# A change to a kernel

A Trainium2 kernel in raw Bass. Each change is traced through the code before it is run; then its result is given, and at the end why.

## The inputs

From the reference program:

~~~python
kernel_name = 'mk_vit_tower_d2_tok_img4096_r4_d197e6'
~~~

The reference program's inputs, by name, type and shape:

~~~text
x: float32 [32, 64, 64, 2]
L0_tok_A_abslog: float32 [64, 64]
L0_tok_A_phase: float32 [64, 64]
L0_attn_Wq: float32 [1024, 1024]
L0_attn_Wk: float32 [1024, 1024]
L0_attn_Wv: float32 [1024, 1024]
L0_attn_Wo: float32 [1024, 1024]
L0_ffn_w_idx: int32 [1024, 1024]
L0_ffn_absmax: float32 [16384]
L0_ffn_bias: float32 [1024]
L1_attn_W_in: float32 [4096, 1024]
L1_attn_conv_w: float32 [2048, 4]
L1_attn_conv_b: float32 [2048]
L1_attn_Wx: float32 [96, 2048]
L1_attn_dt_ln_w: float32 [64]
L1_attn_b_ln_w: float32 [16]
L1_attn_c_ln_w: float32 [16]
L1_attn_Wdt: float32 [2048, 64]
L1_attn_dt_bias: float32 [2048]
L1_attn_A: float32 [2048, 16]
L1_attn_D_param: float32 [2048]
L1_attn_W_out: float32 [1024, 2048]
L1_ffn_W_base: float32 [1024, 1024]
L1_ffn_b_base: float32 [1024]
L1_ffn_W_router: float32 [8, 1024]
L1_ffn_A: float32 [8, 16, 1024]
L1_ffn_B: float32 [8, 1024, 16]
~~~

## The kernel

This version passes the check below. Parts that the changes do not touch are left out, as marked.

~~~python
from contextlib import ExitStack
import numpy as np
import concourse.bass as bass
from concourse import mybir
F32 = mybir.dt.float32
F32R = mybir.dt.float32r
BF16 = mybir.dt.bfloat16
I32 = mybir.dt.int32
ALU = mybir.AluOpType
ACT = mybir.ActivationFunctionType
AXX = mybir.AxisListType.X
P = 128
NSEQ, S, E = 32, 64, 1024
NMODE = 64
KC = E // P
NB = 8
NBLK = NSEQ // NB
T = NB * S
DI = 2048
DC = DI // P
NST, RDT, TAPS = 16, 64, 4
PRM = RDT + 2 * NST
NEXP, RANK = 8, 16
LORA_SCALE = 2.0
PI = float(np.pi)
# ... lines 26 to 29 left out
QKV0, WO0, FFN0, WIN0, GATE0, WOUT0, LA0, LB0, BASE0, NSTRIP = 0, 24, 32, 40, 56, 72, 88, 89, 90, 98
RAW = 2
SPL = 4
AHEAD = 3
G = NST // 2
NQ = NST // 4
XT = T // P
RING = 3
CCOL = {}
def constants():
    cols, at = [], 0
    def put(name, a):
        nonlocal at
        a = np.asarray(a, np.float32).reshape(P, -1)
        CCOL[name] = (at, a.shape[1])
        at += a.shape[1]
        cols.append(a)
# ... lines 47 to 53 left out
    ang = np.tile(np.repeat(ang, 2, axis=0), (2, 1))
# ... lines 55 to 70 left out
    put("t32", np.tile(np.arange(32), (P, 1)))
    put("t32x32", np.tile(32 * np.arange(32), (P, 1)))
# ... lines 73 to 76 left out
    put("tie", np.tile(np.tile(np.arange(NEXP, 0, -1), T // P), (P, 1)))
    return np.concatenate(cols, 1)
CONST_ARRAY = constants()
NCONST = CONST_ARRAY.shape[1]
TURN_HI, TURN_LO = 6.28125, 2 * PI - 6.28125
PI_IN = 3.1415925
LN_EXP = "natural_log_exp_and_others"
ROUND = 12582912.0
TAB_SIN, TAB_A, TAB_E, TAB_STEPS = [8, 16, 24, 32], 47, 49, 75
def bf16_parts(x):
    parts, rest = [], np.float32(x)
    for _ in range(3):
        bits = int(rest.view(np.uint32))
        top = np.uint32((bits + 0x7FFF + ((bits >> 16) & 1)) & 0xFFFF0000).view(np.float32)
        parts.append(float(top))
        rest = np.float32(rest - top)
    assert float(rest) == 0.0
    return parts
def code_parts(code):
    return [(n, p) for n, p in enumerate(bf16_parts(code)) if p != 0.0]
CODES = [(i, c) for i, c in enumerate(NF4) if c != 0.0]
MASKS = 6
HALF = KC * P // 2
def strip_use(i0, jj, n):
    return i0 // n + jj * (4 // n)
class Own:
    def __init__(self, eng, sem, start=0):
        self.eng, self.sem, self.start, self.n = eng, sem, start, 0
    def link(self, ins):
        self.n += 1
        ins.then_inc(self.sem, 1)
        self.eng.wait_ge(self.sem, self.start + self.n)
def tower(nc, ins, out, nblk=NBLK, stop=9):
    with ExitStack() as ctx:
        def sem(name):
            return ctx.enter_context(nc.semaphore(name))
        def sb(name, shape, dt=F32, c=ctx):
            return c.enter_context(nc.sbuf_tensor("sb_" + name, shape, dt))
        h0 = nc.dram_tensor("h_after_tok", [NBLK, P, KC, T], F32, kind="Internal").ap()
        w_ffn = nc.dram_tensor("w_ffn_dequantized", [KC, P, KC * P], F32, kind="Internal").ap()
        gates = nc.dram_tensor("gates", [NBLK, DC, P, T], F32, kind="Internal").ap()
# ... lines 118 to 124 left out
        def C(name, a=0, n=None):
            c0, w = CCOL[name]
            return cst[:, c0 + a:c0 + (w if n is None else a + n)]
# ... lines 128 to 151 left out
        raw = sb("raw", [P, RAW, KC, P])
        wh = sb("wh", [P, SPL, KC, P], F32R)
        wl = sb("wl", [P, SPL, KC, P], F32R)
# ... lines 155 to 157 left out
            xh = sb("xh", [P, KC, T], F32R, c)
            xl = sb("xl", [P, KC, T], F32R, c)
# ... lines 160 to 201 left out
            du = sb("du", [P, T], F32, c)
            spt = sb("spt", [P, 2, T], F32, c)
            dlt = sb("dlt", [P, 2, T], F32, c)
# ... lines 205 to 209 left out
        psg = ctx.enter_context(nc.psum_tensor("psg", [P, 4, 512], F32))
        psx = ctx.enter_context(nc.psum_tensor("psx", [P, 4, 512], F32))
# ... lines 212 to 228 left out
        s_raw = [sem(f"s_raw{n}") for n in range(RAW)]
        s_wh, s_wl, s_strip = sem("s_wh"), sem("s_wl"), sem("s_strip")
        s_h = sem("s_h")
        s_out = sem("s_out")
        s_upd = sem("s_upd")
        s_mean, s_xc, s_sq, s_squ = sem("s_mean"), sem("s_xc"), sem("s_sq"), sem("s_squ")
        s_r0, s_xh, s_xl = sem("s_r0"), sem("s_xh"), sem("s_xl")
# ... lines 236 to 248 left out
        s_bt, s_dgB = sem("s_bt"), sem("s_dgB")
        s_tr, s_duT, s_ur = sem("s_tr"), sem("s_duT"), sem("s_ur")
        s_hst, s_hld = sem("s_hst"), sem("s_hld")
        s_part, s_fin = sem("s_part"), sem("s_fin")
        s_fx = sem("s_fx")
        s_settle = sem("s_settle")
        s_own = {n: sem(f"s_own_{n}") for n in ("norm", "soft", "conv", "scale", "prm", "sp", "y", "route")}
        s_dm, s_sp, s_sp1, s_sp2, s_dlt = sem("s_dm"), sem("s_sp"), sem("s_sp1"), sem("s_sp2"), sem("s_dlt")
# ... lines 257 to 262 left out
            "s_rout", "s_w16", "s_wTm", "s_wT", "s_hw", "s_hwh", "s_hwl"))
        s_rex = sem("s_rex")
        s_lora = sem("s_lora")
        CR_STRIP, CR_WL, CR_UPD, CR_CONV, CR_U, CR_GT = 1, 2, 4, 4, 2, 4
        CR_F, CR_MK = 2, 16
        CR_DM, CR_DLT, CR_SCAN, CR_Y = 2, 1, 2, 2
        block = ctx.enter_context(nc.Block())
        LNU = 4 * KC
        SCALES = 3 + 2 * KC
        def strip_done(b, i):
            return b * NSTRIP + i + 1 + CR_STRIP
        def settle(eng):
            eng.sem_inc(s_settle, 1)
        def loop(eng, n):
            settle(eng)
            return eng.Fori(0, n)
        def filter_tables_act(act):
            for t in range(4):
                act.wait_ge(s_tab, TAB_SIN[t])
                act.activation(tab[:, t, :, :], tab[:, t, :, :], ACT.Sin, bias=0.0).then_inc(s_tabA, 1)
            act.wait_ge(s_tab, TAB_A)
            act.activation(gco[:, 0:2, :], gco[:, 0:2, :], ACT.Sin).then_inc(s_tabA, 1)
            act.wait_ge(s_tab, TAB_E)
            act.activation(etab[:, :, :, :], etab[:, :, :, :], ACT.Exp).then_inc(s_tabA, 1)
            act.activation(gco[:, 2, :], mode[:, 0, :], ACT.Exp).then_inc(s_tabA, 1)
        @block.sync
        def _(sp):
# ... lines 290 to 299 left out
            def load_dq(m, q):
                sp.dma_start(dqi[:, q, :], ins["w_idx"][m, :, q * HALF:(q + 1) * HALF]).then_inc(s_dqi[q], 16)
                sp.dma_start(dqa[:, q, :], ins["absmax"][m, :, q * HALF:(q + 1) * HALF]).then_inc(s_dqi[q], 16)
            def store_dq(m, q):
                sp.wait_ge(s_dq, m * 2 + q + 1)
                sp.dma_start(w_ffn[m, :, q * HALF:(q + 1) * HALF], dqw[:, q, :]).then_inc(s_dqw[q], 16)
# ... lines 306 to 318 left out
            sp.wait_ge(s_h0, 16 * NBLK)
            def strips(b, i0, n4, src, s0):
                with loop(sp, n4) as jj:
                    for q in range(4):
                        i = i0 + q
                        sp.wait_ge(s_wl, b * NSTRIP + jj * 4 + (i - RAW) + 1 + CR_WL)
                        sp.dma_start(raw[:, i % RAW, :, :].rearrange("p k c -> p (k c)"), src[jj * 4 + (s0 + q)]
                                     ).then_inc(s_raw[i % RAW], 16)
            for b in range(nblk):
                if b == 0:
                    sp.dma_start(u[:, 0:KC, :], h0[0]).then_inc(s_h, 16)
                if stop >= 2:
                    strips(b, QKV0, 6, ins["w"], 0)
                    strips(b, WO0, 2, ins["w"], WO0)
                if stop >= 3:
                    strips(b, FFN0, 2, w_ffn, 0)
                if stop >= 4:
# ... lines 336 to 339 left out
                    for q in range(2):
                        sp.dma_start(wdt[:, q, :], ins["wdt"][q]).then_inc(s_wdt[q], 16)
                    strips(b, GATE0, 4, ins["w"], GATE0 - KC)
                    for i in range(WOUT0, WOUT0 + 4):
                        sp.wait_ge(s_wl, b * NSTRIP + i - RAW + 1 + CR_WL)
                        sp.dma_start(raw[:, i % RAW, :, :].rearrange("p k c -> p (k c)"), ins["w"][i - KC]
                                     ).then_inc(s_raw[i % RAW], 16)
                    for q in range(2):
                        sp.wait_ge(s_gst[q], b * (16 * (DC // 2)) + 16 * (DC // 2) + 16)
                        sp.wait_ge(s_bc[q], b * (NST // 2) + NST // 2)
                    settle(sp)
                    for m in range(DC):
# ... lines 352 to 355 left out
                        if m < DC - 2:
                            sp.wait_ge(s_dm, b * DC + m + 1 + CR_DM)
                            sp.dma_start(wdt[:, q, :], ins["wdt"][m + 2]).then_inc(s_wdt[q], 16)
                    sp.wait_ge(s_p, b * DC * G + DC * G)
                    settle(sp)
# ... lines 361 to 365 left out
                if stop >= 5:
                    for i in range(LA0, NSTRIP):
                        sp.wait_ge(s_wl, b * NSTRIP + i - RAW + 1 + CR_WL)
                        sp.dma_start(raw[:, i % RAW, :, :].rearrange("p k c -> p (k c)"), ins["w"][i - KC]
                                     ).then_inc(s_raw[i % RAW], 16)
                done = {1: 0, 2: 8, 3: 16, 4: 24, 5: 40}[min(stop, 5)]
                if stop >= 2:
                    sp.wait_ge(s_upd, b * 40 + done + CR_UPD)
                else:
                    sp.wait_ge(s_h, 16 * b + 16)
                sp.dma_start(out[b], h[:, :, :]).then_inc(s_out, 16)
            sp.wait_ge(s_out, nblk * 16 + 16)
        @block.gpsimd
        def _(pool):
            pool.sem_inc(s_out, 16)
            pool.wait_ge(s_tab, TAB_A)
            for n, (_, code) in enumerate(CODES):
                for part, value in code_parts(code):
                    ins_ = pool.tensor_scalar(dg[:, n, part, :], C("ident"), value, None, ALU.mult)
            ins_.then_inc(s_dg, 1)
            pool.wait_ge(s_tab, TAB_STEPS)
            with pool.Fori(0, S // 2) as jj:
                for q in range(2):
                    f = jj * 2 + q
                    pool.wait_ge(s_px, f + 1)
                    pool.tensor_tensor(kmul[:, q, :, :].rearrange("p k (a b) -> p (k a) b", a=4),
                                       tab[:, 3, bass.ds(f, 1), :].rearrange("p o a -> p (o a)").unsqueeze(2).to_broadcast([P, 32, 32]),
                                       tab[:, 1, bass.ds(f, 1), :].to_broadcast([P, 32, 32]), ALU.mult).then_inc(s_py, 1)
            def split(b, i0, jj=0):
                i = b * NSTRIP + jj * 4 + i0
                pool.wait_ge(s_wh, i + 1)
                pool.tensor_tensor(wl[:, i0 % SPL, :, :], raw[:, i0 % RAW, :, :],
                                   wh[:, i0 % SPL, :, :].bitcast(F32), ALU.subtract).then_inc(s_wl, 1)
            def splits(b, i0, i1):
                for i in range(i0, i1):
                    split(b, i)
            def split_loop(b, i0, n4):
                with loop(pool, n4) as jj:
                    for q in range(4):
                        split(b, i0 + q, jj)
            pool.wait_ge(s_h0, 16 * NBLK)
            pool.sem_inc(s_wl, CR_WL)
            for b in range(nblk):
# ... lines 409 to 413 left out
                if stop >= 4:
                    split_loop(b, WIN0, 8)
                    splits(b, WOUT0, WOUT0 + AHEAD)
                    for q in range(2):
                        pool.wait_ge(s_bc[q], b * (NST // 2) + NST // 2)
                        pool.wait_ge(s_gst[q], b * (16 * (DC // 2)) + 16 * (DC // 2) + 16)
                    settle(pool)
# ... lines 421 to 433 left out
        def _(act):
            A = act.activation
# ... lines 436 to 439 left out
            with act.Fori(0, KC) as jj:
                for q in range(2):
                    act.wait_ge(s_dqi[q], jj * 32 + 32)
                    act.wait_ge(s_mk, jj * 30 + q * 15 + 1)
                    A(dqf[:, q, :], dqi[:, q, :], ACT.Copy).then_inc(s_dqf, 1)
                    for c in range(4):
                        f = jj * 8 + q * 4 + c
                        act.wait_ge(s_filt, f + 1 + CR_F)
                        A(hT[:, :, :, bass.ds(f, 1)].rearrange("p k c o -> p k (c o)"),
                          psg[:, c % 2, 0:KC * NSEQ].rearrange("p (k c) -> p k c", k=KC), ACT.Copy).then_inc(s_hT, 1)
            def split(b, i0, jj=0):
                act.wait_ge(s_raw[i0 % RAW], 16 * (b * (NSTRIP // RAW) + strip_use(i0, jj, RAW) + 1))
                if i0 < 4:
                    act.wait_ge(s_strip, b * NSTRIP + CR_STRIP)
                else:
                    act.wait_ge(s_strip, strip_done(b, jj * 4 + (i0 - SPL)))
                A(wh[:, i0 % SPL, :, :], raw[:, i0 % RAW, :, :], ACT.Copy).then_inc(s_wh, 1)
            def norm(b, L):
                for k in range(KC):
                    act.wait_ge(s_xc, b * LNU + L * KC + k + 1)
                    if L == 0 and b >= 1:
                        act.wait_ge(s_strip, strip_done(b - 1, NSTRIP - 1))
                    A(xh[:, k, :], xc[:, k, :], ACT.Copy).then_inc(s_xh, 1)
                    if k >= 2:
                        act.wait_ge(s_squ, b * LNU + L * KC + k - 1)
                    A(sq[:, k % 2, :], xc[:, k, :], ACT.Square).then_inc(s_sq, 1)
                act.wait_ge(s_squ, b * LNU + L * KC + KC)
                own = Own(act, s_act, b * U_ACT + min(L, 3) + L // 3)
                own.link(A(tA[:, :], psx[:, 1, :], ACT.Ln, bias=C("eps_ln")))
                A(tB[:, :], tA[:, :], ACT.Exp, scale=-0.5).then_inc(s_r0, 1)
            U_ACT = 4 + 1
            act.wait_ge(s_h0, 16 * NBLK)
            for b in range(nblk):
# ... lines 473 to 517 left out
                if stop >= 4:
# ... lines 519 to 527 left out
                    def soft(m):
                        x = psg[:, 2, :]
                        dt_bias = conv[:, m, TAPS + 1:TAPS + 2]
                        at = b * 3 * DC + 3 * m
                        act.wait_ge(s_dlt, b * DC + m + CR_DLT)
                        act.wait_ge(s_dm, b * DC + m + 1 + CR_DM)
                        A(spt[:, 0, :], x, ACT.Abs, bias=dt_bias).then_inc(s_sp, 1)
                        A(dlt[:, m % 2, :], x, ACT.Relu, bias=dt_bias).then_inc(s_sp, 1)
                        act.wait_ge(s_sp, at + 2)
                        A(x, spt[:, 0, :], ACT.Exp, scale=-1.0).then_inc(s_sp, 1)
                        act.wait_ge(s_sp, at + 3)
                        A(spt[:, 1, :], x, ACT.Identity, bias=C("one")).then_inc(s_sp1, 1)
                        act.wait_ge(s_sp1, b * DC + m + 1)
                        A(spt[:, 0, :], spt[:, 1, :], ACT.Ln).then_inc(s_sp2, 1)
                    def transposed(m):
                        act.wait_ge(s_tr, b * DC + m + 1)
                        if m >= 2:
                            act.wait_ge(s_ur, b * DC * G + (m - 1) * G)
                        A(duT[:, m % 2, :], psg[:, 3, :], ACT.Copy).then_inc(s_duT, 1)
                    def diagonal(m):
                        act.wait_ge(s_y, b * DC + m - 1 + CR_Y)
                        A(dgD[:, m % 2, :], C("ident"), ACT.Copy, scale=conv[:, m, TAPS + 2:TAPS + 3]).then_inc(s_dgD, 1)
                    def parts(m):
                        act.wait_ge(s_acc, b * DC * NQ + m * NQ + NQ)
                        if m >= 1:
                            act.wait_ge(s_fin, b * DC + m)
                        for r in range(2):
                            ins_ = A(twin[:, r, :], psg[:, r, :], ACT.Copy)
                        ins_.then_inc(s_part, 1)
                    def decay(m, k):
                        act.wait_ge(s_dlt, b * DC + m + 1 + CR_DLT)
                        if m * NQ + k >= RING:
                            act.wait_ge(s_scan, b * DC * G + m * G + 2 * k + 2 - 2 * RING + CR_SCAN)
                        for n in range(4):
                            ins_ = A(dA[:, (m * NQ + k) % RING, :, n, 1:S], dlt[:, m % 2, :].rearrange("p (b s) -> p b s", b=NB)[:, :, 1:S],
                                     ACT.Exp, scale=a_sb[:, m * NST + 4 * k + n:m * NST + 4 * k + n + 1])
                        ins_.then_inc(s_dA, 1)
                    def prm_square():
                        act.wait_ge(s_prm, 2 * b + 1)
                        A(sq[0:PRM, 0, :], psx[0:PRM, 0, :], ACT.Square).then_inc(s_prms, 1)
                    def prm_root():
                        act.wait_ge(s_prm, 2 * b + 2)
                        own = Own(act, s_act, b * U_ACT + 3)
                        own.link(A(tA[0:PRM, :], psx[0:PRM, 1, :], ACT.Ln, bias=C("eps_rms")[0:PRM, :]))
                        A(tB[0:PRM, :], tA[0:PRM, :], ACT.Exp, scale=-0.5).then_inc(s_prmA, 1)
                    def prm_high():
                        act.wait_ge(s_xs, b + 1)
                        A(xsh[0:PRM, :], xs[0:PRM, :], ACT.Copy).then_inc(s_xsh, 1)
                    def spread_even(k):
                        act.wait_ge(s_hst, 16 * b + 16)
                        for n in (4 * k, 4 * k + 2):
                            act.wait_ge(s_bcm, b * NST + n + 1)
                            A((cb_lo, cb_hi)[n // 8][:, n // 4 % 2, :, n % 4, :],
                              psx[:, n % 4, :].rearrange("p (b s) -> p b s", b=NB), ACT.Copy).then_inc(s_bc[0], 1)
                    for m in range(DC):
# ... lines 583 to 589 left out
                        if m == 0:
                            A(pick[0:PRM, :, :], C("ident", RDT + NST, NST)[0:PRM, :].unsqueeze(2).to_broadcast([PRM, NST, P]),
                              ACT.Copy).then_inc(s_pick, 1)
                        if m == 1:
                            prm_square()
# ... lines 595 to 603 left out
                            soft(0)
                        if m == 9:
                            diagonal(0)
                        if m == 11:
                            transposed(0)
                    act.preload_act_table_set(LN_EXP)
                    act.wait_ge(s_z, b + 1)
                    decay(0, 0)
                    decay(0, 1)
                    for m in range(DC):
# ... lines 614 to 617 left out
                            parts(m - 1)
                        decay(m, 3)
                        if m < DC - 1:
                            diagonal(m + 1)
                            decay(m + 1, 0)
                            transposed(m + 1)
                            decay(m + 1, 1)
                    parts(DC - 1)
                    act.wait_ge(s_y, (b + 1) * DC + CR_Y)
                    for m in range(DC):
                        A(yh[:, m, :], u[:, m, :], ACT.Copy).then_inc(s_yh, 1)
                    if stop >= 5:
                        with loop(act, 4) as jj:
# ... lines 631 to 635 left out
                if stop >= 5:
# ... lines 637 to 640 left out
                    act.wait_ge(s_wTm, b + 1)
                    A(wT[:, :], psx[:, 1, :], ACT.Copy).then_inc(s_wT, 1)
                    act.wait_ge(s_hw, b + 1)
                    A(hwh[:, :], wT[:, :], ACT.Copy).then_inc(s_hwh, 1)
                    for i in range(BASE0 + 2, NSTRIP):
                        split(b, i)
        @block.tensor
        def _(pe):
# ... lines 649 to 668 left out
                        ins_.then_inc(s_filt, 1)
            def strip(b, i0, jj, bank, X, Xl, start=True, stop_=True, k0=0):
                pe.wait_ge(s_wl, b * NSTRIP + jj * 4 + i0 + 1 + CR_WL)
                s_ = i0 % SPL
                n = 0
                for w_, x_ in ((wh, X), (wl, X), (wh, Xl)):
                    for k in range(KC):
                        ins_ = mm(psg[:, bank, :], w_[:, s_, k, :], x_[:, k0 + k, :],
                                  start=start and n == 0, stop=stop_ and n == 3 * KC - 1)
                        n += 1
                return ins_.then_inc(s_strip, 1)
            def normed(b, L):
                return (lambda k: pe.wait_ge(s_xh, b * LNU + L * KC + k + 1),
                        lambda k: pe.wait_ge(s_xl, b * LNU + L * KC + k + 1))
            def stat(b, L, k):
                pe.wait_ge(s_sq, b * LNU + L * KC + k + 1)
                mm(psx[:, 1, :], C("mean"), sq[:, k % 2, :], start=(k == 0), stop=(k == KC - 1)).then_inc(s_squ, 1)
            def strip_pair(b, i0, jj, banks, X, Xl, ready, one_chunk=False, L=None):
                for s in range(2):
                    pe.wait_ge(s_wl, b * NSTRIP + jj * 4 + i0 + s + 1 + CR_WL)
                    for k in range(KC):
                        kk = k + (KC * s if one_chunk else 0)
                        if s == 0 or one_chunk:
                            ready[0](kk)
                        for n, w_ in enumerate((wh, wl)):
                            mm(psg[:, banks[s], :], w_[:, (i0 + s) % SPL, k, :], X[:, kk, :],
                               start=(k == 0 and n == 0 and not (one_chunk and s)), stop=False)
                        if s == 0 and L is not None:
                            stat(b, L, k)
                for s in range(2):
                    for k in range(KC):
                        kk = k + (KC * s if one_chunk else 0)
                        if s == 0 or one_chunk:
                            ready[1](kk)
                        ins_ = mm(psg[:, banks[s], :], wh[:, (i0 + s) % SPL, k, :], Xl[:, kk, :],
                                  start=False, stop=(k == KC - 1 and not (one_chunk and not s)))
                    ins_.then_inc(s_strip, 1)
            def first_mean(b):
                pe.wait_ge(s_h, 16 * b + 16)
                for k in range(KC):
                    ins_ = mm(psx[:, 0, :], C("mean"), u[:, k, :], start=(k == 0), stop=(k == KC - 1))
                ins_.then_inc(s_mean, 1)
            def norm(b, L):
                pe.wait_ge(s_hs, (3 * b + L) * (KC + 1))
                mm(psx[:, 0, :], C("mean"), hs[:, :], start=True, stop=True).then_inc(s_mean, 1)
            def upd(b, n):
                pe.wait_ge(s_upd, b * 40 + n + CR_UPD)
            def out_loop(b, i0, p, X, Xl, ready=None, L=None):
                for jj in range(2):
                    for q in range(4):
                        if ready and q < 2 and jj == 0:
                            if q == 0:
                                upd(b, 8 * p + 1 - 3)
                                strip_pair(b, i0, 0, (0, 1), X, Xl, ready, L=L)
                            continue
                        upd(b, 8 * p + jj * 4 + q - 3)
                        strip(b, i0 + q, jj, q, X, Xl)
            for b in range(nblk):
                if stop >= 2:
                    if b == 0:
                        first_mean(0)
                    for j in range(KC + 1):
                        if j < KC:
                            if j >= 1:
                                pe.wait_ge(s_qk, b * 16 + 2 * j - 1)
                                strip(b, 3 * j, 0, 0, xh, xl)
                            else:
                                strip_pair(b, 0, 0, (0, 1), xh, xl, normed(b, 0), L=0)
                        if j >= 1:
                            pe.wait_ge(s_prob, b * KC + j)
                            for t in range(4):
# ... lines 740 to 787 left out
                if stop >= 4:
# ... lines 789 to 796 left out
                    def tokens(a, i):
                        return a.rearrange("p (j t e) -> p j t e", j=2, e=2)[:, i // 2, :, i % 2]
                    def delta(m):
                        if m >= 1:
                            pe.wait_ge(s_dlt, b * DC + m + CR_DLT)
                        if m >= 3:
                            pe.wait_ge(s_y, b * DC + m - 2 + CR_Y)
                        pe.wait_ge(s_wdt[m % 2], 16 * (b * (DC // 2) + m // 2 + 1))
                        mm(psg[:, 2, :], wdt[:, m % 2, :], xs[0:RDT, :], start=True, stop=True).then_inc(s_dm, 1)
                    def transposes(m):
                        pe.wait_ge(s_dlt, b * DC + m + 1 + CR_DLT)
                        if m == 0:
                            pe.wait_ge(s_dgB, b + 1)
                        else:
                            pe.wait_ge(s_duT, b * DC + m)
                        for i in range(XT):
                            ins_ = pe.transpose(psg[:, 3, i * P:(i + 1) * P], tokens(du[:, :], i), C("ident"))
                        ins_.then_inc(s_tr, 1)
# ... lines 815 to 827 left out
                    def sums(m, k, half):
                        if half == 0:
                            if k == 0 and m >= 1:
                                pe.wait_ge(s_part, b * DC + m)
                            pe.wait_ge(s_p, b * DC * G + m * G + 2 * k + 2)
                            settle(pe)
# ... lines 834 to 840 left out
                            ins_.then_inc(s_acc, 1)
                    def finals(m, busy):
                        if busy:
                            pe.wait_ge(s_dlt, b * DC + m + 3 + CR_DLT)
                        pe.wait_ge(s_dgD, b * DC + m + 1)
                        mm(psg[:, 2, :], dgD[:, m % 2, :], u[:, m, :], start=True, stop=False)
                        pe.wait_ge(s_part, b * DC + m + 1)
                        for r in range(2):
                            ins_ = mm(psg[64 * r:64 * r + 64, 2, :], C("fold"), twin[:, r, :], start=False, stop=True)
                        ins_.then_inc(s_fin, 1)
                    def sums_due(step):
                        if step >= 0:
                            m, at = step // G, step % G
                            sums(m, at // 2, at % 2)
                    def prm_sums():
                        for m in range(DC):
                            pe.wait_ge(s_u, b * DC + m + 1 + CR_U)
                            ins_ = mm(psx[0:PRM, 0, :], wxT[:, m, :], u[:, m, :], start=(m == 0), stop=(m == DC - 1))
                        ins_.then_inc(s_prm, 1)
                    def prm_means():
                        pe.wait_ge(s_prms, b + 1)
                        mm(psx[0:PRM, 1, :], C("rms", 0, PRM)[0:PRM, :], sq[0:PRM, 0, :], start=True, stop=True).then_inc(s_prm, 1)
                    def b_columns():
                        pe.wait_ge(s_xsl, b + 1)
                        for i in range(XT):
                            ins_ = pe.transpose(psg[:, 3, i * PRM:(i + 1) * PRM], tokens(xs[0:PRM, :], i),
                                                C("ident", 0, PRM)[0:PRM, :])
                        ins_.then_inc(s_bt, 1)
                    def c_rows(k):
                        if k == 0:
                            pe.wait_ge(s_pick, b + 1)
                        for n in range(4 * k, 4 * k + 4):
                            if n >= 4:
                                pe.wait_ge(s_bc[n % 2], b * (NST // 2) + (n - 4) // 2 + 1)
                            mm(psx[:, n % 4, :], pick[0:PRM, n, :], xsh[0:PRM, :], start=True, stop=False)
                            mm(psx[:, n % 4, :], pick[0:PRM, n, :], xsl[0:PRM, :], start=False, stop=True).then_inc(s_bcm, 1)
# ... lines 877 to 897 left out
                    for m in range(DC):
                        for g in range(G):
# ... lines 900 to 903 left out
                            if g == G - 1 and m < DC - 2:
                                delta(m + 2)
                            sums_due(m * G + g - 3)
                            if g == 4 and m >= 1:
                                finals(m - 1, m < DC - 1)
                            if g == 5 and m < DC - 1:
                                transposes(m + 1)
                    for step in range(DC * G - 3, DC * G):
                        sums_due(step)
                    pe.wait_ge(s_y, b * DC + DC - 1 + CR_Y)
# ... lines 914 to 924 left out
                if stop >= 5:
                    norm(b, 3)
                    pe.wait_ge(s_wl, b * NSTRIP + LA0 + 1 + CR_WL)
                    for k in range(KC):
                        pe.wait_ge(s_xh, b * LNU + 3 * KC + k + 1)
                        for n, w_ in enumerate((wh, wl)):
                            mm(psg[:, 0, :], w_[:, LA0 % SPL, k, :], xh[:, k, :], start=(k == 0 and n == 0), stop=False)
                        stat(b, 3, k)
                    settle(pe)
                    for t in range(T // P):
# ... lines 935 to 937 left out
                    ins_.then_inc(s_rout, 1)
                    for k in range(KC):
                        pe.wait_ge(s_xl, b * LNU + 3 * KC + k + 1)
                        ins_ = mm(psg[:, 0, :], wh[:, LA0 % SPL, k, :], xl[:, k, :], start=False, stop=(k == KC - 1))
                    ins_.then_inc(s_strip, 1)
                    pe.wait_ge(s_rstd, b + 1)
                    for t in range(T // P):
# ... lines 945 to 950 left out
                    pe.wait_ge(s_hwl, b + 1)
                    pe.wait_ge(s_wl, b * NSTRIP + LB0 + 1 + CR_WL)
                    for m in range(KC):
                        if m >= 4:
                            upd(b, 24 + m - 3)
                        for n, (w_, x_) in enumerate(((wh, hwh), (wl, hwh), (wh, hwl))):
                            ins_ = mm(psg[:, (m + 1) % 4, :], w_[:, LB0 % SPL, m, :], x_[:, :], start=(n == 0), stop=(n == 2))
                        ins_.then_inc(s_lora if m < KC - 1 else s_strip, 1)
                    if b + 1 < nblk:
                        first_mean(b + 1)
# ... lines 961 to 964 left out
        def _(v):
# ... lines 966 to 987 left out
            def reduce_turns(dst, ang, tmp, cols):
                own.link(ts(tmp, ang, 1.0 / (2 * PI), C("phase", cols, 1), ALU.mult, ALU.add))
                own.link(ts(tmp, tmp, ROUND, None, ALU.add))
                own.link(ts(tmp, tmp, ROUND, None, ALU.subtract))
                own.link(stt(dst, tmp, -TURN_HI, ang, ALU.mult, ALU.add))
                own.link(stt(dst, tmp, -TURN_LO, dst, ALU.mult, ALU.add))
                own.link(ts(dst, dst, C("phase_rad", cols, 1), None, ALU.add))
                own.link(ts(dst, dst, PI_IN, -PI_IN, ALU.min, ALU.max))
# ... lines 996 to 1071 left out
            def newton(own, var, eps, r0, tmp, r):
                own.link(stt(tmp, var, eps, r0, ALU.add, ALU.mult))
                own.link(tt(tmp, tmp, r0, ALU.mult))
                own.link(ts(tmp, tmp, -0.5, 1.5, ALU.mult, ALU.add))
                own.link(tt(r, r0, tmp, ALU.mult))
            def centre(b, L, k):
                x = u if L == 0 else h
                tt(xc[:, k, :], x[:, k, :], psx[:, 0, :], ALU.subtract).then_inc(s_xc, 1)
            def norm(b, L):
                def low(k):
                    v.wait_ge(s_xh, b * LNU + L * KC + k + 1)
                    tt(xl[:, k, :], xc[:, k, :], xh[:, k, :].bitcast(F32), ALU.subtract).then_inc(s_xl, 1)
                if L == 0 and b >= 1:
                    for k in range(KC):
                        low(k)
                else:
                    v.wait_ge(s_mean, 4 * b + L + 1)
                    for k in range(KC):
                        centre(b, L, k)
                        if k >= 2:
                            low(k - 2)
                    low(KC - 2)
                    low(KC - 1)
                v.wait_ge(s_r0, 4 * b + L + 1)
                newton(Own(v, s_own["norm"], b * 16 + L * 4), psx[:, 1, :], C("eps_ln"), tB[:, :], tA[:, :], rstd[:, :])
                if L == 0:
                    r = rstd[:, :].rearrange("p (b s) -> p b s", b=NB)
                    own = Own(v, s_own["scale"], b * SCALES)
                    own.link(tt(rcos[:, :, :], over_b("cos"), r, ALU.mult))
                    own.link(tt(rsin[:, :, :], over_b("sin"), r, ALU.mult))
                if L == 3:
                    v.sem_inc(s_rstd, 1)
            def scaled(b, at, x):
                Own(v, s_own["scale"], b * SCALES + at).link(tt(x, x, rstd[:, :], ALU.mult))
            def hk(m):
                return h[:, m, :] if isinstance(m, int) else h[:, bass.ds(m, 1), :].rearrange("p o t -> p (o t)")
            def start_sum(b, L):
                settle(v)
                v.memset(hs[:, :], 0.0).then_inc(s_hs, 1)
            def add_to_sum(b, L, m):
                v.wait_ge(s_upd, b * 40 + (L - 1) * 8 + m + 1 + CR_UPD)
                v.wait_ge(s_hs, (3 * b + L - 1) * (KC + 1) + m + 1)
                tt(hs[:, :], hs[:, :], hk(m), ALU.add).then_inc(s_hs, 1)
# ... lines 1115 to 1135 left out
            def over_b(name, lo=0, hi=P):
                return C(name)[lo:hi, :].unsqueeze(1).to_broadcast([hi - lo, NB, S])
            for b in range(nblk):
# ... lines 1139 to 1196 left out
                if stop >= 4:
# ... lines 1198 to 1205 left out
                            def tap(k):
                                return conv[:, bass.ds(m, 1), k:k + 1].rearrange("p o t -> p (o t)")
# ... lines 1208 to 1216 left out
                    def soft_sum(m):
                        x = psg[:, 2, :]
                        own = Own(v, s_own["sp"], b * 3 * DC + m * 3)
                        v.wait_ge(s_sp1, b * DC + m + 1)
                        own.link(stt(x, spt[:, 1, :], 1.0, x, ALU.subtract, ALU.subtract))
                        own.link(tt(x, dlt[:, m % 2, :], x, ALU.subtract))
                    def drive_sum(m):
                        x = psg[:, 2, :]
                        own = Own(v, s_own["sp"], b * 3 * DC + m * 3 + 2)
                        v.wait_ge(s_sp2, b * DC + m + 1)
                        if m >= 1:
                            v.wait_ge(s_tr, b * DC + m)
                        own.link(tt(dlt[:, m % 2, :], spt[:, 0, :], x, ALU.add))
                        tt(du[:, :], dlt[:, m % 2, :], u[:, m, :], ALU.mult).then_inc(s_dlt, 1)
                    def gated(m):
                        v.wait_ge(s_fin, b * DC + m + 1)
                        v.wait_ge(s_gin[m % 2], 16 * (b * (DC // 2) + m // 2 + 1))
                        tt(u[:, m, :], psg[:, 2, :], gin[:, m % 2, :], ALU.mult).then_inc(s_y, 1)
                    def scan(m, g):
                        k, j = g // 2, g % 2
                        v.wait_ge(s_ur, b * DC * G + m * G + g + 1)
                        if j == 0:
                            v.wait_ge(s_dA, b * DC * NQ + m * NQ + k + 1)
                            if m * NQ + k >= RING:
                                v.wait_ge(s_acc, b * DC * NQ + m * NQ + k + 1 - RING)
                        x = (m * NQ + k) % RING
                        v.tensor_tensor_scan(wst[:, x, 4 * j:4 * j + 4, :, :].rearrange("p b n s -> p (b n s)"),
                                             dA[:, x, 4 * j:4 * j + 4, :, :].rearrange("p b n s -> p (b n s)"),
                                             psx[:, 2 * j:2 * j + 2, :].rearrange("p a t -> p (a t)"), 0.0,
                                             ALU.mult, ALU.add).then_inc(s_scan, 1)
                    def prm_norm():
                        v.wait_ge(s_prmA, b + 1)
                        own = Own(v, s_own["prm"], b * 4)
                        newton(own, psx[0:PRM, 1, :], C("eps_rms")[0:PRM, :], tB[0:PRM, :], tA[0:PRM, :], tB[0:PRM, :])
                        stt(xs[0:PRM, :], psx[0:PRM, 0, :], lnw[0:PRM, :], tB[0:PRM, :], ALU.mult, ALU.mult).then_inc(s_xs, 1)
                    def prm_low():
                        v.wait_ge(s_xsh, b + 1)
                        tt(xsl[0:PRM, :], xs[0:PRM, :], xsh[0:PRM, :].bitcast(F32), ALU.subtract).then_inc(s_xsl, 1)
                    def diagonals():
                        v.wait_ge(s_bt, b + 1)
                        for i in range(XT):
                            for e in range(2):
                                ins_ = tt(dgB[:, i, :, e, :, :],
                                          psg[:, 3, i * PRM + RDT:i * PRM + RDT + NST].rearrange("p (k n) -> p k n", n=4)
                                          .unsqueeze(3).to_broadcast([P, NQ, 4, 32]),
                                          C("token", 32 * e, 32).unsqueeze(1).unsqueeze(1).to_broadcast([P, NQ, 4, 32]), ALU.mult)
                        ins_.then_inc(s_dgB, 1)
                    def spread_odd(k):
                        v.wait_ge(s_hst, 16 * b + 16)
                        for n in (4 * k + 1, 4 * k + 3):
                            v.wait_ge(s_bcm, b * NST + n + 1)
                            v.tensor_copy((cb_lo, cb_hi)[n // 8][:, n // 4 % 2, :, n % 4, :],
                                          psx[:, n % 4, :].rearrange("p (b s) -> p b s", b=NB)).then_inc(s_bc[1], 1)
# ... lines 1270 to 1308 left out
                    def by_e(a):
                        return a.rearrange("p (t e) -> p t e", e=NEXP)
                    def spread(a):
                        return a.unsqueeze(2).to_broadcast([P, T // P, NEXP])
# ... lines 1313 to 1356 left out
def strips_of(wT):
    i, o = wT.shape
    a = wT.reshape(i // (KC * P), KC, P, o // P, P).transpose(3, 0, 2, 1, 4)
    return a.reshape(o // P, i // (KC * P), P, KC * P)
# ... lines 1361 to 1386 left out
def kernel(**inputs):
# ... lines 1388 to 1391 left out
    for name, a in laid_out(inputs).items():
        a = np.ascontiguousarray(a)
        arrays[f"in_{name}"] = a
        aps[name] = nc.dram_tensor(f"in_{name}", a.shape, mybir.dt.from_np(a.dtype), kind="ExternalInput").ap()
    out = nc.dram_tensor("out_0", (NBLK, P, KC, T), F32, kind="ExternalOutput").ap()
# ... lines 1397 to 1401 left out
~~~

## The check

Each version is built for the chip and then run in the instruction-level simulator with its race detector on. The run must end, and the outputs must be finite and agree with the reference within bounds. A version can fail by a data race, a semaphore race, a deadlock, NaN or inf, wrong values, a read of memory that it has not written, or a refusal by the build. The simulator fills memory that was never written with NaN and refuses most reads of bytes that still belong to an earlier tile. The race detector takes semaphore waits and drains, with what follows from them, as order. Queue order serves between TensorE's matmuls and transposes, except in the row-tile case below; on another engine it does not order a compute instruction's write after an earlier compute instruction's read, whatever the distance. It also counts as data races, when nothing orders them, two engines on one PSUM bank and 32-partition quadrant, reads included; two matmuls from different row tiles of one tiling mode into one bank and quadrant; and two Pool instructions in which different Q7 cores both read or both write the same 16 partitions, the cores being counted from each operand's start partition. A wait on an engine's compute instruction covers its earlier compute instructions. Most reads of SBUF or PSUM bytes last written under another tensor's name are refused, padding included.

## Change 1, to the kernel above

~~~diff
--- before.py
+++ after.py
@@ -249,7 +249,7 @@
         s_bt, s_dgB = sem("s_bt"), sem("s_dgB")
         s_tr, s_duT, s_ur = sem("s_tr"), sem("s_duT"), sem("s_ur")
         s_hst, s_hld = sem("s_hst"), sem("s_hld")
-        s_part, s_fin = sem("s_part"), sem("s_fin")
+        s_part, s_fin, s_dlc = sem("s_part"), sem("s_fin"), sem("s_dlc")
         s_fx = sem("s_fx")
         s_settle = sem("s_settle")
         s_own = {n: sem(f"s_own_{n}") for n in ("norm", "soft", "conv", "scale", "prm", "sp", "y", "route")}
@@ -263,6 +263,7 @@
             "s_rout", "s_w16", "s_wTm", "s_wT", "s_hw", "s_hwh", "s_hwl"))
         s_rex = sem("s_rex")
         s_lora = sem("s_lora")
+        s_xfree = sem("s_xfree")
         CR_STRIP, CR_WL, CR_UPD, CR_CONV, CR_U, CR_GT = 1, 2, 4, 4, 2, 4
         CR_F, CR_MK = 2, 16
         CR_DM, CR_DLT, CR_SCAN, CR_Y = 2, 1, 2, 2
@@ -271,6 +272,8 @@
         SCALES = 3 + 2 * KC
         def strip_done(b, i):
             return b * NSTRIP + i + 1 + CR_STRIP
+        def slot(b, i):
+            return (b * NSTRIP + i) % SPL
         def settle(eng):
             eng.sem_inc(s_settle, 1)
         def loop(eng, n):
@@ -324,11 +327,18 @@
                         sp.wait_ge(s_wl, b * NSTRIP + jj * 4 + (i - RAW) + 1 + CR_WL)
                         sp.dma_start(raw[:, i % RAW, :, :].rearrange("p k c -> p (k c)"), src[jj * 4 + (s0 + q)]
                                      ).then_inc(s_raw[i % RAW], 16)
+            def first_strips(b):
+                for i in range(4):
+                    sp.wait_ge(s_wl, b * NSTRIP + i - RAW + 1 + CR_WL)
+                    sp.dma_start(raw[:, i % RAW, :, :].rearrange("p k c -> p (k c)"), ins["w"][i]
+                                 ).then_inc(s_raw[i % RAW], 16)
             for b in range(nblk):
                 if b == 0:
                     sp.dma_start(u[:, 0:KC, :], h0[0]).then_inc(s_h, 16)
                 if stop >= 2:
-                    strips(b, QKV0, 6, ins["w"], 0)
+                    if b == 0:
+                        first_strips(0)
+                    strips(b, QKV0 + 4, 5, ins["w"], 4)
                     strips(b, WO0, 2, ins["w"], WO0)
                 if stop >= 3:
                     strips(b, FFN0, 2, w_ffn, 0)
@@ -368,6 +378,8 @@
                         sp.wait_ge(s_wl, b * NSTRIP + i - RAW + 1 + CR_WL)
                         sp.dma_start(raw[:, i % RAW, :, :].rearrange("p k c -> p (k c)"), ins["w"][i - KC]
                                      ).then_inc(s_raw[i % RAW], 16)
+                if b + 1 < nblk:
+                    first_strips(b + 1)
                 done = {1: 0, 2: 8, 3: 16, 4: 24, 5: 40}[min(stop, 5)]
                 if stop >= 2:
                     sp.wait_ge(s_upd, b * 40 + done + CR_UPD)
@@ -394,8 +406,8 @@
             def split(b, i0, jj=0):
                 i = b * NSTRIP + jj * 4 + i0
                 pool.wait_ge(s_wh, i + 1)
-                pool.tensor_tensor(wl[:, i0 % SPL, :, :], raw[:, i0 % RAW, :, :],
-                                   wh[:, i0 % SPL, :, :].bitcast(F32), ALU.subtract).then_inc(s_wl, 1)
+                pool.tensor_tensor(wl[:, slot(b, i0), :, :], raw[:, i0 % RAW, :, :],
+                                   wh[:, slot(b, i0), :, :].bitcast(F32), ALU.subtract).then_inc(s_wl, 1)
             def splits(b, i0, i1):
                 for i in range(i0, i1):
                     split(b, i)
@@ -449,16 +461,14 @@
                           psg[:, c % 2, 0:KC * NSEQ].rearrange("p (k c) -> p k c", k=KC), ACT.Copy).then_inc(s_hT, 1)
             def split(b, i0, jj=0):
                 act.wait_ge(s_raw[i0 % RAW], 16 * (b * (NSTRIP // RAW) + strip_use(i0, jj, RAW) + 1))
-                if i0 < 4:
-                    act.wait_ge(s_strip, b * NSTRIP + CR_STRIP)
-                else:
+                if b or i0 >= SPL:
                     act.wait_ge(s_strip, strip_done(b, jj * 4 + (i0 - SPL)))
-                A(wh[:, i0 % SPL, :, :], raw[:, i0 % RAW, :, :], ACT.Copy).then_inc(s_wh, 1)
+                A(wh[:, slot(b, i0), :, :], raw[:, i0 % RAW, :, :], ACT.Copy).then_inc(s_wh, 1)
             def norm(b, L):
                 for k in range(KC):
                     act.wait_ge(s_xc, b * LNU + L * KC + k + 1)
                     if L == 0 and b >= 1:
-                        act.wait_ge(s_strip, strip_done(b - 1, NSTRIP - 1))
+                        act.wait_ge(s_xfree, b)
                     A(xh[:, k, :], xc[:, k, :], ACT.Copy).then_inc(s_xh, 1)
                     if k >= 2:
                         act.wait_ge(s_squ, b * LNU + L * KC + k - 1)
@@ -539,6 +549,9 @@
                         A(spt[:, 1, :], x, ACT.Identity, bias=C("one")).then_inc(s_sp1, 1)
                         act.wait_ge(s_sp1, b * DC + m + 1)
                         A(spt[:, 0, :], spt[:, 1, :], ACT.Ln).then_inc(s_sp2, 1)
+                    def settled(m):
+                        act.wait_ge(s_dlt, b * DC + m + 1 + CR_DLT)
+                        A(dlt[:, m % 2, :], psg[:, 2, :], ACT.Copy).then_inc(s_dlc, 1)
                     def transposed(m):
                         act.wait_ge(s_tr, b * DC + m + 1)
                         if m >= 2:
@@ -555,7 +568,7 @@
                             ins_ = A(twin[:, r, :], psg[:, r, :], ACT.Copy)
                         ins_.then_inc(s_part, 1)
                     def decay(m, k):
-                        act.wait_ge(s_dlt, b * DC + m + 1 + CR_DLT)
+                        act.wait_ge(s_dlc, b * DC + m + 1)
                         if m * NQ + k >= RING:
                             act.wait_ge(s_scan, b * DC * G + m * G + 2 * k + 2 - 2 * RING + CR_SCAN)
                         for n in range(4):
@@ -604,6 +617,8 @@
                             soft(0)
                         if m == 9:
                             diagonal(0)
+                        if m == 10:
+                            settled(0)
                         if m == 11:
                             transposed(0)
                     act.preload_act_table_set(LN_EXP)
@@ -618,10 +633,11 @@
                             parts(m - 1)
                         decay(m, 3)
                         if m < DC - 1:
-                            diagonal(m + 1)
+                            settled(m + 1)
                             decay(m + 1, 0)
                             transposed(m + 1)
                             decay(m + 1, 1)
+                            diagonal(m + 1)
                     parts(DC - 1)
                     act.wait_ge(s_y, (b + 1) * DC + CR_Y)
                     for m in range(DC):
@@ -669,13 +685,15 @@
                         ins_.then_inc(s_filt, 1)
             def strip(b, i0, jj, bank, X, Xl, start=True, stop_=True, k0=0):
                 pe.wait_ge(s_wl, b * NSTRIP + jj * 4 + i0 + 1 + CR_WL)
-                s_ = i0 % SPL
+                s_ = slot(b, i0)
                 n = 0
                 for w_, x_ in ((wh, X), (wl, X), (wh, Xl)):
                     for k in range(KC):
                         ins_ = mm(psg[:, bank, :], w_[:, s_, k, :], x_[:, k0 + k, :],
                                   start=start and n == 0, stop=stop_ and n == 3 * KC - 1)
                         n += 1
+                        if n == 2 * KC and isinstance(jj, int) and i0 + 4 * jj == NSTRIP - 1:
+                            ins_.then_inc(s_xfree, 1)
                 return ins_.then_inc(s_strip, 1)
             def normed(b, L):
                 return (lambda k: pe.wait_ge(s_xh, b * LNU + L * KC + k + 1),
@@ -691,7 +709,7 @@
                         if s == 0 or one_chunk:
                             ready[0](kk)
                         for n, w_ in enumerate((wh, wl)):
-                            mm(psg[:, banks[s], :], w_[:, (i0 + s) % SPL, k, :], X[:, kk, :],
+                            mm(psg[:, banks[s], :], w_[:, slot(b, i0 + s), k, :], X[:, kk, :],
                                start=(k == 0 and n == 0 and not (one_chunk and s)), stop=False)
                         if s == 0 and L is not None:
                             stat(b, L, k)
@@ -700,7 +718,7 @@
                         kk = k + (KC * s if one_chunk else 0)
                         if s == 0 or one_chunk:
                             ready[1](kk)
-                        ins_ = mm(psg[:, banks[s], :], wh[:, (i0 + s) % SPL, k, :], Xl[:, kk, :],
+                        ins_ = mm(psg[:, banks[s], :], wh[:, slot(b, i0 + s), k, :], Xl[:, kk, :],
                                   start=False, stop=(k == KC - 1 and not (one_chunk and not s)))
                     ins_.then_inc(s_strip, 1)
             def first_mean(b):
@@ -733,6 +751,8 @@
                                 pe.wait_ge(s_qk, b * 16 + 2 * j - 1)
                                 strip(b, 3 * j, 0, 0, xh, xl)
                             else:
+                                if b >= 1:
+                                    upd(b - 1, 32 + 6)
                                 strip_pair(b, 0, 0, (0, 1), xh, xl, normed(b, 0), L=0)
                         if j >= 1:
                             pe.wait_ge(s_prob, b * KC + j)
@@ -798,7 +818,7 @@
                         return a.rearrange("p (j t e) -> p j t e", j=2, e=2)[:, i // 2, :, i % 2]
                     def delta(m):
                         if m >= 1:
-                            pe.wait_ge(s_dlt, b * DC + m + CR_DLT)
+                            pe.wait_ge(s_dlc, b * DC + m)
                         if m >= 3:
                             pe.wait_ge(s_y, b * DC + m - 2 + CR_Y)
                         pe.wait_ge(s_wdt[m % 2], 16 * (b * (DC // 2) + m // 2 + 1))
@@ -841,7 +861,7 @@
                             ins_.then_inc(s_acc, 1)
                     def finals(m, busy):
                         if busy:
-                            pe.wait_ge(s_dlt, b * DC + m + 3 + CR_DLT)
+                            pe.wait_ge(s_dlc, b * DC + m + 3)
                         pe.wait_ge(s_dgD, b * DC + m + 1)
                         mm(psg[:, 2, :], dgD[:, m % 2, :], u[:, m, :], start=True, stop=False)
                         pe.wait_ge(s_part, b * DC + m + 1)
@@ -904,10 +924,10 @@
                             if g == G - 1 and m < DC - 2:
                                 delta(m + 2)
                             sums_due(m * G + g - 3)
+                            if g == 4 and m < DC - 1:
+                                transposes(m + 1)
                             if g == 4 and m >= 1:
                                 finals(m - 1, m < DC - 1)
-                            if g == 5 and m < DC - 1:
-                                transposes(m + 1)
                     for step in range(DC * G - 3, DC * G):
                         sums_due(step)
                     pe.wait_ge(s_y, b * DC + DC - 1 + CR_Y)
@@ -928,7 +948,7 @@
                     for k in range(KC):
                         pe.wait_ge(s_xh, b * LNU + 3 * KC + k + 1)
                         for n, w_ in enumerate((wh, wl)):
-                            mm(psg[:, 0, :], w_[:, LA0 % SPL, k, :], xh[:, k, :], start=(k == 0 and n == 0), stop=False)
+                            mm(psg[:, 0, :], w_[:, slot(b, LA0), k, :], xh[:, k, :], start=(k == 0 and n == 0), stop=False)
                         stat(b, 3, k)
                     settle(pe)
                     for t in range(T // P):
@@ -938,7 +958,7 @@
                     ins_.then_inc(s_rout, 1)
                     for k in range(KC):
                         pe.wait_ge(s_xl, b * LNU + 3 * KC + k + 1)
-                        ins_ = mm(psg[:, 0, :], wh[:, LA0 % SPL, k, :], xl[:, k, :], start=False, stop=(k == KC - 1))
+                        ins_ = mm(psg[:, 0, :], wh[:, slot(b, LA0), k, :], xl[:, k, :], start=False, stop=(k == KC - 1))
                     ins_.then_inc(s_strip, 1)
                     pe.wait_ge(s_rstd, b + 1)
                     for t in range(T // P):
@@ -954,7 +974,7 @@
                         if m >= 4:
                             upd(b, 24 + m - 3)
                         for n, (w_, x_) in enumerate(((wh, hwh), (wl, hwh), (wh, hwl))):
-                            ins_ = mm(psg[:, (m + 1) % 4, :], w_[:, LB0 % SPL, m, :], x_[:, :], start=(n == 0), stop=(n == 2))
+                            ins_ = mm(psg[:, (m + 1) % 4, :], w_[:, slot(b, LB0), m, :], x_[:, :], start=(n == 0), stop=(n == 2))
                         ins_.then_inc(s_lora if m < KC - 1 else s_strip, 1)
                     if b + 1 < nblk:
                         first_mean(b + 1)
@@ -1226,8 +1246,8 @@
                         v.wait_ge(s_sp2, b * DC + m + 1)
                         if m >= 1:
                             v.wait_ge(s_tr, b * DC + m)
-                        own.link(tt(dlt[:, m % 2, :], spt[:, 0, :], x, ALU.add))
-                        tt(du[:, :], dlt[:, m % 2, :], u[:, m, :], ALU.mult).then_inc(s_dlt, 1)
+                        own.link(tt(x, spt[:, 0, :], x, ALU.add))
+                        tt(du[:, :], x, u[:, m, :], ALU.mult).then_inc(s_dlt, 1)
                     def gated(m):
                         v.wait_ge(s_fin, b * DC + m + 1)
                         v.wait_ge(s_gin[m % 2], 16 * (b * (DC // 2) + m // 2 + 1))
~~~

### Trace

1. The hunks, in order.
 - Semaphores `s_dlc` and `s_xfree` are added. `slot(b, i)` replaces `i % SPL` for `wh`/`wl`.
 - SP: `first_strips(b)` loads `raw` for strips 0..3. The loop then starts at `QKV0 + 4` with 5 trips, and block b+1's first four loads move ahead of `out[b]`.
 - Pool `split` uses `slot`. Act `split` does too, with a new `s_strip` wait.
 - Act `norm` waits on `s_xfree`, not on the last strip.
 - Act: `settled(m)` copies `psg` bank 2 into `dlt`, `decay` waits on `s_dlc`, and `diagonal` moves later.
 - PE: `strip`, `strip_pair`, LA and LB use `slot`. `s_xfree` is incremented mid-strip, and `upd(b - 1, 38)` precedes the first pair.
 - PE: `delta` and `finals` wait on `s_dlc`, and `transposes(m + 1)` runs before `finals(m - 1)` at g == 4.
 - Vector: `drive_sum` writes its sum into bank 2 instead of `dlt`.

2. Slots. 98 % 4 = 2, so block 1's strips 0, 1, 2, 3 take slots 2, 3, 0, 1. Does the Act wait name the slot's last reader? For b = 1, i0 = 0 the wait is `strip_done(1, -4)` = 98 - 4 + 1 + 1 = 96, which is strip 94 done, and 94 % 4 = 2. For i0 = 3: 99, strip 97, 97 % 4 = 1. Both match. Middle: i = 50 in block 1 is global 148, slot 0, and waits for global 144, slot 0. For b = 0, i0 < 4 the wait vanishes; no earlier strip has been in `wh` there, and Act's `act.wait_ge(s_h0, 16 * NBLK)` stands before its block loop. Loop steps of 4 do not change the slot. A left-out direct index of `wh` cannot be checked; each printed one is converted.

3. `wl`: Pool waits `s_wh >= i + 1`. That Act write followed the `s_strip` wait, so PE's reads of both the old `wh` and `wl` are finished.

4. Loads. Block 0: `first_strips(0)` waits 1, 2, 3, 4 against `CR_WL = 2`, so two issue at once. The loop's first trip, i = 4, jj = 0, reads `src[4]` and waits 0 + 2 + 1 + 2 = 5, strip 2 split. Its last trip, jj = 4, q = 3, reads strip 23. 4 + 20 = 24 strips, as before. For b + 1 = 1, i = 0 the wait is 98 - 2 + 1 + 2 = 99, strip 96 split, the previous holder of `raw[0]`. RAW divides 98, so `s_raw` counts are unchanged and one load per slot is in flight.

5. Can SP hang before `out[b]`? Loads 2 and 3 need splits 0 and 1 of block b+1. These need raw loads already issued, and strips 94 and 95 of block b. Could Act's `norm(b+1, 0)` precede split 0? PE's `stat`, needed for that norm's end, sits behind the `s_wl` wait for strip 0, so split 0 comes earlier. That norm needs only `s_xc`, `s_xfree` and `s_squ`. `first_mean(b + 1)` is issued in block b, so its load of `u` does not hang on `out[b]`. No printed wait leads from `s_out` back to these splits.

6. `s_xfree`. In `strip`, n == 16 is the last `(wl, X)` matmul. `isinstance(jj, int)` holds in `out_loop`, and 90 + 3 + 4 = 97, so there is one increment per block. Act in block b waits `>= b`: correct. The remaining eight matmuls read `wh` and `Xl`, so `xh` is free.

7. `xl` looks exposed: `low(k)` writes `xl` after `s_xh`, which no longer implies that strip 97's `xl` reads are over. What else orders it? The strip's bank must be added to `h`. Pool cannot read PSUM by the Trainium skill's PSUM page, and an Act instruction takes no second tensor. So the update is Vector's, behind strip 97's `s_strip`, and `norm(b+1, 0)` follows in Vector's stream. The update lines themselves are left out.

8. PSUM at the block edge. `upd(b - 1, 38)` waits for 38 updates plus credit. Index 36 is bank 0 (jj = 1, q = 0) and 37 is bank 1, exactly the banks `strip_pair` writes. Banks 2 and 3 come later, after `ready[1]` waits on `s_xl`. Vector issues those after its updates, so the wait covers 38 and 39. `sq` is safe because Act already waited for all `s_squ` of L = 3.

9. Bank 2, one m. `delta(m)` writes; Act `soft` reads, and overwrites `x` by Exp; Vector `soft_sum` follows `s_sp1`. `drive_sum` then runs `tt(x, spt[:, 0, :], x, ALU.add)`, linked, and `tt(du, x, u)`. Each has one PSUM input, and the write is fp32, legal on that page. `settled(m)` waits `s_dlt >= b*16 + m + 2`, so Vector has finished with the bank. `dlt[m % 2]` was last read by `soft_sum`, earlier still. Act's own Relu write completed before Act passed `s_sp`.

10. Does PE overwrite bank 2 before `settled` reads it? `delta(m)` waits `s_dlc >= b*16 + m`, i.e. `settled(m - 1)`. `finals(m - 1, True)` at m = 1 waits 3, `settled(2)`. At m = 15 `finals(14, False)` has no such wait; PE earlier ran `finals(13, True)` with 16, so `settled(15)` is past. `delta(m + 2)` still follows `gated(m - 1)` through `s_y`.

11. `decay` reads `dlt` written on Act, with the self-wait `s_dlc >= b*16 + m + 1`: ordered. The opposite direction, Relu of `soft(m + 1)` over the bytes read by `decay(m - 1, 3)`, is covered by the self-wait of `decay(m, 0)`, `s_dlc >= b*16 + m + 1`: that is `settled(m)`, issued on Act after `decay(m - 1, 3)`. The place of `soft` is in left-out lines, but no order there is removed, since each replaced wait is stronger.

12. Deadlock in the scan loop. PE at (m, 4) needs `drive(m + 1)`, then `settled(m + 1)` and `parts(m - 1)`. Act reaches `settled` after `decay(m, 3)`, which needs `scan(m, 1)`. PE's own `sums(m, 0, 0)` at g = 3 already required `s_p` of 8m + 2, hence that scan. `diagonal(m + 1)` waits for `gated(m - 1)`, hence `finals(m - 1)`, whose needs (dgD of m - 1, `parts(m - 1)`, `settled(m + 1)`) all precede it on Act. `transposed(m + 1)` needs `transposes(m + 1)`, now before `finals` on PE, whose `s_duT` is met by `transposed(m)` in the trip before. Last: `diagonal(15)` in trip 14 needs `finals(13)`, which needs `settled(15)`, earlier in that trip. No cycle. At m = 0 `transposes(1)` moves to g = 4, where PE already stalls for the corresponding drive in later m.

13. Prologue. `settled(0)` at m == 10 waits for `drive_sum(0)`, and `transposed(0)` at 11 already depended on it. The place of `delta(1)` on PE is left out. Were it ahead of gate strip 10 it would wait on Act's m == 10; the printed lines show no such thing.

14. Forecast: no printed line shows a fault. The riskiest new access is the early rewrite of `xh`/`xl` across blocks. `act.wait_ge(s_xfree, b)` closes `xh`, and Vector's own wait for strip 97 closes `xl`. The remaining doubt is the unseen prologue order.

Verdict before the run: it passes the check (chance of passing: 80 in 100).

### Result

The version passed the check. It also gave the right result on a Trainium2 chip.

## Why change 1 passed

A near version failed with a data race:

~~~text
PsumBankConflict: PSUM bank conflict (core 0): PE WRITE(psg) and the earlier DVE READ(psg) both use PSUM bank 0, partitions 0-31, and nothing orders them: the earlier instruction is DVE instruction #1125 and engine PE is only synchronized with DVE instructions through #1122.
[cut]
~~~

From that version to this one:

~~~diff
--- before.py
+++ after.py
@@ -752,4 +752,6 @@
                                 strip(b, 3 * j, 0, 0, xh, xl)
                             else:
+                                if b >= 1:
+                                    upd(b - 1, 32 + 6)
                                 strip_pair(b, 0, 0, (0, 1), xh, xl, normed(b, 0), L=0)
                         if j >= 1:
~~~

The easiest place to break was bank 0 at the block edge. Earlier, SP passed `sp.wait_ge(s_upd, b * 40 + done + CR_UPD)`, with `done` 40, before loading the next block's first strip. That load reached PE through `s_raw`, `s_wh` and `s_wl`, so PE's first pair followed every Vector update of block b. The change puts `first_strips(b + 1)` ahead of that wait and cuts this chain.

What remains is weaker. Strip 97, the last in `out_loop`, waits `upd(b, 8 * p + jj * 4 + q - 3)`: 32 + 4 + 3 - 3 = 36 updates. Update indices 36 and 37 use banks 0 and 1, which `strip_pair(b, 0, 0, (0, 1), ...)` writes next. `upd(b - 1, 32 + 6)` waits for 38 and so covers both.

The near version differs only by lacking that wait. Its message names a PE write and an earlier DVE read of `psg` bank 0, with PE synchronized through #1122 and the read at #1125. The read is likely update index 36; the message does not name the line. The deciding rule, that two engines on one bank and quadrant need an order, comes from the message and from the Trainium skill's PSUM page, which says the hardware raises an error rather than arbitrating.

The trace in hindsight. The forecast was right. Step 8 decided it: 38 updates cover indices 36 and 37, banks 0 and 1, and the near version's race is what their absence gives. 

One thing was missed. Step 5 treated the move of `first_strips` only as a possible hang and did not name the `s_upd` wait on SP that had ordered the banks until then. Step 14 ranked `xh`/`xl` as riskier than bank 0.

Steps 7 and 8 rest on left-out Vector lines for `xl` and for banks 2 and 3; step 11 on the unseen place of `soft`, step 12 on the `s_p` lines and step 13 on the prologue. The pass settles these doubts for the checker; the chip result shows only right values.

To carry over. When loads are moved ahead of a wait on an issuing queue, list what that wait ordered through the load's whole semaphore chain, including PSUM banks the load never touches, and check that each consumer still has a wait that covers the last reader of its bank.
